# A change to a kernel

A Trainium2 kernel in raw Bass. Each change is traced through the code before it is run; then its result is given, and at the end why.

## The inputs

From the reference program:

~~~python
kernel_name = 'mk_vit_tower_cls_d2_tok_img1024_r4_108501'
~~~

The reference program's inputs, by name, type and shape:

~~~text
x: float32 [8, 1, 512, 256]
cls_tok: float32 [1, 1, 256]
L0_tok_w_qkv: float32 [768, 256]
L0_tok_b_qkv: float32 [768]
L0_tok_w_out: float32 [256, 256]
L0_tok_b_out: float32 [256]
L0_attn_W_alpha_w: float32 [256, 256]
L0_attn_W_alpha_b: float32 [256]
L0_attn_W_B_w: float32 [256, 256]
L0_attn_W_B_b: float32 [256]
L0_attn_W_C_w: float32 [256, 256]
L0_attn_W_C_b: float32 [256]
L0_attn_D_param: float32 [256]
L0_attn_ln_w: float32 [256]
L0_attn_ln_b: float32 [256]
L0_ffn_w1: float32 [1024, 256]
L0_ffn_conv_w: float32 [1024, 1, 3]
L0_ffn_conv_b: float32 [1024]
L0_ffn_w2: float32 [256, 1024]
L1_attn_W_in: float32 [1024, 256]
L1_attn_conv_w: float32 [512, 1, 4]
L1_attn_conv_b: float32 [512]
L1_attn_A_log: float32 [512, 16]
L1_attn_W_dt: float32 [512, 64]
L1_attn_b_dt: float32 [512]
L1_attn_W_B: float32 [16, 256]
L1_attn_W_C: float32 [16, 256]
L1_attn_W_out: float32 [256, 512]
L1_ffn_w_gate: float32 [1024, 256]
L1_ffn_w_up: float32 [1024, 256]
L1_ffn_w_down: float32 [256, 1024]
~~~

## The kernel

This version passes the check below. Parts that the changes do not touch are left out, as marked.

~~~python
from contextlib import ExitStack
import numpy as np
import concourse.bass as bass
from concourse import mybir
F32 = mybir.dt.float32
BF16 = mybir.dt.bfloat16
ALU = mybir.AluOpType
ACT = mybir.ActivationFunctionType
AX_X = mybir.AxisListType.X
RADD = bass.bass_isa.ReduceOp.add
B, S, D = 8, 512, 256
T = S + 1
P = 128
KT = D // P
H, HD = 16, 16
HG = 4
NG = H // HG
QT = S // P
HID = 1024
HT = HID // P
DI, NS, DTR = 512, 16, 64
DT = DI // P
PAIR = 2
# ... lines 24 to 29 left out
BANK = 512
ROWS_MAX = 6 * HD
KROWS = ROWS_MAX + 2
# ... lines 33 to 35 left out
_n = 0
for _name, _k in (("bq", 2), ("bk", 2), ("bo", 2), ("lnw", 2), ("lnb", 2), ("ba", 2), ("bB", 2), ("bC", 2),
                  ("Dp", 2), ("cls", 2), ("cw", 3 * HT), ("cb", HT), ("mw", 4 * DT), ("mb", DT), ("bdt", DT),
                  ("alog", DT * NS)):
    VEC[_name] = _n
    _n += _k
NVEC = _n
SETUP_POOL = 6
SETUP_DVE = 6 + 5 + 2 + 15 + 1
DVE_TILES = 5
POOL_F = (1, 2, 4, 5, 7)
# ... lines 47 to 53 stand in the diff
    mine = [k for k in range(HT) if (k in shared) == (c in shared)]
    return p * len(mine) + mine.index(c) + 1
Q_STEPS = (3, 3, 4, 5)
# ... lines 57 to 62 stand in the diff
        for p in range(PAIR):
            order.extend((n, p) for n in names)
    def ln(q):
        each(f"mean{q}")
        each(f"var{q}")
    def quantiser(q):
        if q % 2:
            each(f"T{q}", f"I{q}", f"S{q}")
        else:
            each(f"T{q}")
            each(f"I{q}", f"S{q}")
    order.extend((n, 0) for n in QK_ORDER)
# ... lines 75 to 83 left out
    for s in range(PAIR * HT + CONV_LAG):
        if s < PAIR * HT:
            order.append((f"f{s % HT}", s // HT))
        if s >= CONV_LAG and (s - CONV_LAG) % HT in PE_CONV:
            order.append((f"v{(s - CONV_LAG) % HT}c", (s - CONV_LAG) // HT))
    quantiser(1)
    each("g0", "g1")
    ln(3)
    each(*[f"d{c}" for c in range(DT)])
    each("bc")
    each(*[f"x{c}" for c in range(DT)])
# ... lines 95 to 105 stand in the diff
for _i, _f in enumerate(plan_fills()):
    if _f:
        FILLS[_f] = (_i % 4, sum(1 for _s, _ in FILLS.values() if _s == _i % 4))
NFILL = [sum(1 for s, _ in FILLS.values() if s == k) for k in range(4)]
NGRP = PAIR * NG
# ... lines 111 to 148 left out
def build(nc, x, w, scratch, out):
    with ExitStack() as ctx:
        def sb(name, shape, dt=F32):
            return ctx.enter_context(nc.sbuf_tensor(name, shape, dt))
        signals = []
        def signal(name):
            signals.append(ctx.enter_context(nc.semaphore(name)))
            return signals[-1]
# ... lines 157 to 160 left out
        w1 = sb("w1", [P, KT, HID], BF16); w2 = sb("w2", [P, HT, D], BF16)
        wg = sb("wg", [P, KT, HID], BF16); wu = sb("wu", [P, KT, HID], BF16); wd = sb("wd", [P, HT, D], BF16)
        wx = sb("wx", [P, KT, DI]); wz = sb("wz", [P, KT, DI])
        wdt = sb("wdt", [P, DI])
        wbc = sb("wbc", [P, KT, 96])
        wout = sb("wout", [P, DT, D])
        vec = sb("vec", [P, NVEC])
        aneg = sb("aneg", [P, DT * NS])
        sel = sb("sel", [96, 32], BF16)
        ones96 = sb("ones96", [96, P], BF16)
# ... lines 171 to 176 stand in the diff
        eps = sb("eps", [P, 1]); eps_sq = sb("eps_sq", [P, 1])
        wsum = sb("wsum", [P, 8]); wtot = sb("wtot", [P, 8]); wscale = sb("wscale", [P, 8])
        winv = sb("winv", [P, 8])
        tok = sb("tok", [P, PAIR, 5, len(CHUNKS)])
        hres = sb("hres", [P, PAIR, KT, T])
        onorm = sb("onorm", [P, NG, S])
        osb = sb("osb", [P, S]); lsum = sb("lsum", [P, S])
        negmax = sb("negmax", [P, 2, HG * QT])
        nm_rows = sb("nm_rows", [HG * QT, 2, P], BF16)
# ... lines 186 to 222 left out
        def mid2(p, n):
            o = p * 4 * DT * T + n * KT * T
            return mid[:, o:o + KT * T].rearrange("p (c t) -> p c t", c=KT)
        def mid1(p, n):
            o = p * 4 * DT * T + n * T
            return mid[:, o:o + T]
        def mid4(p, n):
            o = p * 4 * DT * T + n * DT * T
            return mid[:, o:o + DT * T].rearrange("p (c t) -> p c t", c=DT)
        def mid_bf(p, n, c):
            o = p * 4 * DT * T + n * KT * T
            return mid[:, o:o + c * T // 2 + c % 2].bitcast(BF16)[:, 0:c * T].rearrange("p (c t) -> p c t", c=c)
# ... lines 235 to 249 left out
        psum = ctx.enter_context(nc.psum_tensor("psum", [P, 8 * BANK], F32))
        def slot(name, p, rows=P):
            s, _ = FILLS[name, p]
            o = s * 2 * BANK + BANK - SPLIT
            return psum[0:rows, o:o + T]
        def flat_slot(name, p):
            s, _ = FILLS[name, p]
            return psum[:, s * 2 * BANK:s * 2 * BANK + BANK]
        def chunk(name, p, c):
            s, _ = FILLS[name, p]
# ... lines 260 to 272 left out
        y_psum = psum[:, 0:4 * BANK].rearrange("p (c t) -> p c t", c=DT)
        c_psum = psum[:, 6 * BANK:7 * BANK]
        b_psum = psum[:, 7 * BANK:8 * BANK]
# ... lines 276 to 279 left out
        pe_done, act_done, dve_done, pool_done = (
            ctx.enter_context(nc.semaphore(f"{n}_done")) for n in ("pe", "act", "dve", "pool"))
# ... lines 282 to 289 left out
        full = [signal(f"slot{k}_full") for k in range(4)]
# ... lines 291 to 313 left out
        ln_centered = signal("ln_centered")
        ln_squared = signal("ln_squared")
        ln_rstd = signal("ln_rstd")
        ln_normed = signal("ln_normed")
        affine = signal("affine")
# ... lines 319 to 330 left out
        q_ready = signal("q_ready")
# ... lines 332 to 356 left out
        first_state = signal("first_state")
# ... lines 358 to 360 left out
        b_copied = signal("b_copied")
        b_pool = signal("b_pool")
        tail_pool = signal("tail_pool")
        tail_dve = signal("tail_dve")
        y_tail = signal("y_tail")
        scanned = signal("scanned")
# ... lines 367 to 372 stand in the diff
        g_dve = signal("g_dve")
        g_silu = signal("g_silu")
        prod = signal("prod")
        prod_abs = signal("prod_abs")
# ... lines 377 to 389 left out
        def q_of(q, p):
            return q * PAIR + p + 1
        def ln_of(q, p):
            return q_of(max(q - 1, 0), p)
# ... lines 394 to 398 left out
            return q_step(q, p, 4 if q == 3 else 2)
        readers = {}
        for p in range(PAIR):
            for k, name in enumerate(QK_ORDER):
# ... lines 403 to 409 stand in the diff
                readers[f"S{q}", p] = (rows_copied, 2 * q_of(q, p))
            for c in range(2):
                readers[f"v{c}", p] = (v_ready, 2 * p + c + 1)
                readers[f"a{c}", p] = (alpha_ready, 2 * p + c + 1)
                readers[f"u{c}", p] = (u_ready, 2 * p + c + 1)
# ... lines 415 to 421 stand in the diff
                readers[f"f{c}", p] = (f_copied if c in POOL_F else f_dve, tile_count(POOL_F, p, c))
                readers[f"G{c}", p] = (g_copied if c in POOL_G else g_dve, tile_count(POOL_G, p, c))
                readers[f"U{c}", p] = (prod, HT * p + c + 1)
            for c in range(DT):
                readers[f"x{c}", p] = (m_tap, 3 * (DT * p + c) + 3)
                readers[f"z{c}", p] = (z_silu, DT * p + c + 1)
                readers[f"d{c}", p] = (sp_pre, DT * p + c + 1)
            readers["bc", p] = (bc_split, 6 * p + 2)
        in_slot = {place: key for key, place in FILLS.items()}
        def wait_full(eng, name, p):
            s, n = FILLS[name, p]
            eng.wait_ge(full[s], n + 1)
        block = ctx.enter_context(nc.Block())
        @block.sync
        def _(sp):
# ... lines 437 to 451 left out
            def turn(i, last):
                def stack_heads(j):
                    def rows(dst, slots, k, part):
                        o = j % 2 * (P // 2)
                        for n, which in enumerate(slots):
                            if which == part:
                                sp.dma_start(dst[HD * n:HD * n + HD, HG * j:HG * j + HG, :],
                                             parts[0][o:o + P // 2, part, QK_PLACE[k]]).then_inc(stacked0[j], 16)
# ... lines 460 to 503 left out
                for p in range(PAIR):
                    sp.wait_ge(h_ready, 2 * PAIR + 2 * p + 2)
                    sp.dma_start(out[i * PAIR + p].rearrange("k p t -> p k t"), hres[:, p]).then_inc(stored, 16)
# ... lines 507 to 517 left out
        def _(pe):
# ... lines 519 to 521 left out
            def turn_products(i):
                def slot_free(name, p):
                    s, n = FILLS[name, p]
                    if n:
                        sig, k = readers[in_slot[s, n - 1]]
                        pe.wait_ge(sig, k)
                def fill(name, p, products, rows=P):
                    slot_free(name, p)
                    o = slot(name, p, rows)
                    for a, b in ((0, SPLIT), (SPLIT, T)):
                        for n, (lhs, rhs) in enumerate(products):
                            mm = nc.tensor.matmul(o[:, a:b], lhs, rhs[:, a:b], start=(n == 0),
                                                  stop=(n == len(products) - 1))
                    mm.then_inc(full[FILLS[name, p][0]], 1)
# ... lines 536 to 541 left out
                def convolve(p, c):
                    slot_free(f"v{c}c", p)
                    o, f = slot(f"v{c}c", p), padded(p, c)
                    for a, b in ((0, SPLIT), (SPLIT, T)):
                        for k in range(3):
                            mm = nc.tensor.matmul(o[:, a:b], tap(c, k), f[:, a + k:b + k], start=(k == 0), stop=(k == 2))
                    mm.then_inc(full[FILLS[f"v{c}c", p][0]], 1)
                def layer_norm(q, stream):
                    for p in range(PAIR):
                        if q == 2:
# ... lines 552 to 559 stand in the diff
                        fill(f"mean{q}", p, [(mean_w[:, :], stream(p)[:, k]) for k in range(KT)])
                    for p in range(PAIR):
                        pe.wait_ge(ln_squared, ln_of(q, p))
                        sq = big_sq(p) if q == 3 else mid2(p, 2)
                        fill(f"var{q}", p, [(mean_w[:, :], sq[:, k]) for k in range(KT)])
                def token_maxima(q, pairs=range(PAIR)):
                    for p in pairs:
                        if q % 2 == 0 and p == 0:
                            warm(f"T{q}", p, WARM[f"T{q}"])
                        elif q % 2 and p == 1:
                            warm(f"T{q}", p, WARM[f"T{q}_1"])
                        if q == 3:
                            pe.wait_ge(prod_max, (HT - 1) * (p + 1))
                        else:
                            pe.wait_ge(absmax_part, q_of(q, p))
                        slot_free(f"T{q}", p)
                        for c, (t0, n) in enumerate(CHUNKS):
                            mm = nc.tensor.transpose(chunk(f"T{q}", p, c)[0:n, :], mid1(p, 6)[:, t0:t0 + n], ident[:, :])
# ... lines 578 to 584 stand in the diff
                            slot_free(f"{name}{q}", p)
                            o = slot(f"{name}{q}", p)
                            for c, (t0, n) in enumerate(CHUNKS):
                                mm = nc.tensor.matmul(o[:, t0:t0 + n], tok[0:n, p, which, c:c + 1].broadcast_to([n, P]),
                                                      ident[0:n, 0:n], start=True, stop=True)
                            mm.then_inc(full[FILLS[f"{name}{q}", p][0]], 1)
                def heads_product(name, p):
                    slot_free(name, p)
                    wt, c = (wq if name[0] == "q" else wk), int(name[1])
                    for k in range(KT):
                        mm = nc.tensor.matmul(flat_slot(name, p), wt[:, k, c * P:(c + 1) * P], xin[:, p, k],
                                              start=(k == 0), stop=(k == KT - 1))
                    mm.then_inc(full[FILLS[name, p][0]], 1)
                def v_product(p, c):
                    slot_free(f"v{c}", p)
                    o = flat_slot(f"v{c}", p).rearrange("p (t e) -> p t e", t=2)
                    for t in range(2):
                        q0 = (2 * c + t) * P
                        for k in range(KT):
                            mm = nc.tensor.matmul(o[:, t], xin[:, p, k, q0:q0 + P], wv[:, k],
                                                  start=(k == 0), stop=(k == KT - 1))
                    mm.then_inc(full[FILLS[f"v{c}", p][0]], 1)
# ... lines 607 to 617 left out
                def shifted(h, t):
# ... lines 619 to 626 left out
                    mm = nc.tensor.matmul(st_unit(v)[:, t % 2], k_stack[0:KROWS, h % H, t * P:(t + 1) * P],
                                          q_stack[0:KROWS, h % H, :], start=True, stop=True)
                    if t % 2:
                        mm.then_inc(st_full, 1)
                def values(g, t):
# ... lines 632 to 635 left out
                    for j in range(HG):
                        mm = nc.tensor.matmul(pv_bank[32 * j:32 * j + 32, :], vaug[:, g // NG, t, HG * (g % NG) + j],
# ... lines 638 to 640 left out
                def project_group(p, c, g):
                    mm = nc.tensor.matmul(unit(("O", p, c)), wo[:, g, c * P:(c + 1) * P], normed(NG * p + g),
# ... lines 643 to 717 left out
                for p in range(PAIR):
                    pe.wait_ge(q_ready, q_of(1, p))
# ... lines 720 to 723 left out
                for p in range(PAIR):
                    pe.wait_ge(ln_normed, q_of(3, p))
# ... lines 726 to 743 left out
                def spread_b(k):
                    if k:
                        pe.wait_ge(b_copied, k)
                    spread_row(k, k % NS, b_psum).then_inc(b_spread, 1)
                def spread_c(k):
# ... lines 749 to 752 left out
                    spread_row(k, NS + k % NS, c_psum).then_inc(c_spread, 1)
                def add_y(k):
                    n = k % NS
                    pe.wait_ge(hc_ready, k + 1)
                    if n == 0 and k:
                        pe.wait_ge(gated, k // NS)
                    for c in range(DT):
# ... lines 760 to 765 stand in the diff
                for k in range(PAIR * NS):
                    if k + 2 < PAIR * NS:
# ... lines 768 to 780 stand in the diff
                    else:
# ... lines 782 to 805 stand in the diff
                        fill(f"y{c}", p, [(wd[:, k, c * P:(c + 1) * P], mid_bf(p, 5, HT)[:, k]) for k in range(HT)])
                pe.wait_ge(res_scaled, 2 * PAIR + 1)
                keep_busy(flat_slot("y0", 0), WARM_END)
                for s in range(4):
                    pe.wait_ge(full[s], NFILL[s])
                pe.drain().then_inc(pe_done, 1)
            def first_products(turn):
# ... lines 813 to 815 left out
                for name in QK_ORDER:
                    wt, c = (wq if name[0] == "q" else wk), int(name[1])
                    for k in range(KT):
                        mm = nc.tensor.matmul(flat_slot(name, 0), wt[:, k, c * P:(c + 1) * P], xin[:, 0, k],
                                              start=(k == 0), stop=(k == KT - 1))
                    mm.then_inc(full[FILLS[name, 0][0]], 1)
# ... lines 822 to 827 left out
        def _(act):
            def run(o, a, func, **kw):
                return nc.scalar.activation(o, a, func, **kw)
            def load_ln_exp():
                nc.scalar.preload_act_table_set("natural_log_exp_and_others")
            act.wait_ge(weights_in, 16 * n_plain)
            act.wait_ge(setup_dve, 1)
            run(aneg[:, :], vec[:, VEC["alog"]:VEC["alog"] + DT * NS], ACT.Exp).then_inc(setup_act, 1)
            act.wait_ge(setup_dve, SETUP_DVE)
# ... lines 837 to 844 stand in the diff
                def layer_norm(q):
                    for p in range(PAIR):
                        act.wait_ge(ln_centered, ln_of(q, p))
                        xc = big_un(p) if q == 3 else mid2(p, 0)
                        sq = big_sq(p) if q == 3 else mid2(p, 2)
                        run(sq, xc, ACT.Square).then_inc(ln_squared, 1)
                    if q == 0:
                        rstd(0, "var0", 14, scale=1.0 + EPS, bias=eps_sq[:, 0:1])
                        rstd(1, "var0", 15, bias=eps[:, 0:1])
                    else:
                        rstd(q, f"var{q}", 14, bias=eps[:, 0:1])
                def rstd(n, name, row, **kw):
                    for p in range(PAIR):
                        wait_full(act, name, p)
                        run(mid1(p, row), slot(name, p), ACT.Ln, **kw).then_inc(ln_rstd, 1)
                    for p in range(PAIR):
                        act.wait_ge(ln_rstd, 2 * PAIR * n + p + 1)
                        run(mid1(p, row), mid1(p, row), ACT.Exp, scale=-0.5).then_inc(ln_rstd, 1)
                load_ln_exp()
                for p in range(PAIR):
                    for name, c in zip(QK_ORDER, QK_PLACE):
                        wait_full(act, name, p)
                        run(parts[p][:, 0, c], flat_slot(name, p), ACT.Identity,
                            bias=col("b" + name[0], int(name[1]))).then_inc(qk_high, 1)
                for k, c in enumerate(QK_PLACE):
                    act.wait_ge(qk_rest, 12 + k + 1)
                    run(parts[1][:, 1, c], qkf[:, 1, c], ACT.Copy).then_inc(qk_mid, 1)
                act.wait_ge(qk_low, 4)
                def exponentials(h, u):
# ... lines 874 to 879 left out
                    run(probs[:, h // HG % 2, h % HG, 2 * u:2 * u + 2], st_unit(v), ACT.Exp,
                        scale=HD ** -0.5).then_inc(probs_ready, 1)
                def copy_outputs(r):
# ... lines 883 to 885 left out
                    run(osb[:, :], pv_bank, ACT.Copy).then_inc(o_copied, 1)
                def invert_sums(r):
                    act.wait_ge(l_shuffled, r + 1)
                    run(normed(r), (lsum2 if r == 6 else lsum)[:, :], ACT.Ln).then_inc(l_inverse, 1)
                    act.wait_ge(l_inverse, 2 * r + 1)
                    run(normed(r), normed(r), ACT.Exp, scale=-1.0).then_inc(l_inverse, 1)
# ... lines 892 to 904 left out
                for p in range(PAIR):
                    act.wait_ge(ln_normed, q_of(0, p))
                    for c in range(KT):
                        run(mid2(p, 1)[:, c], mid2(p, 1)[:, c], ACT.Identity, bias=col("lnb", c),
                                      scale=col("lnw", c)).then_inc(affine, 1)
# ... lines 910 to 922 left out
                for s in range(PAIR * HT + 5):
# ... lines 924 to 928 left out
                    if 0 <= p < PAIR and c not in PE_CONV:
                        act.wait_ge(f_pool if c in POOL_F else f_dve, tile_count(POOL_F, p, c))
                        run(big8(p, 1)[:, c], big8(p, 0)[:, c], ACT.Identity, bias=col("cb", c),
                                     scale=col("cw", 3 * c + 1)).then_inc(f_mid, 1)
# ... lines 933 to 936 left out
                    elif 0 <= p < PAIR:
                        act.wait_ge(f_tap2, tile_count(PE_CONV, p, c))
                        run(big8(p, 1)[:, c], big8(p, 1)[:, c], ACT.Silu).then_inc(f_silu, 1)
# ... lines 940 to 942 left out
                for p in range(PAIR):
                    for c in range(DT):
                        wait_full(act, f"d{c}", p)
                        run(mid4(p, 2)[:, c], slot(f"d{c}", p), ACT.Identity, bias=col("bdt", c)).then_inc(sp_pre, 1)
                    act.wait_ge(sp_pre, DT * (p + 1))
                    run(mid4(p, 3), mid4(p, 2), ACT.Abs).then_inc(sp_act, 1)
                def first_tap(p, c):
                    wait_full(act, f"x{c}", p)
                    run(mid4(p, 0)[:, c], slot(f"x{c}", p), ACT.Identity, bias=col("mb", c),
                                  scale=col("mw", 4 * c + 3)).then_inc(m_tap0, 1)
                for p in range(PAIR):
                    act.wait_ge(sp_act, p + 1)
                    run(mid4(p, 3), mid4(p, 3), ACT.Exp, scale=-1.0).then_inc(sp_act, 1)
                for p in range(PAIR):
# ... lines 957 to 959 left out
                    run(big4(p, 0), mid4(p, 3), ACT.Ln, bias=1.0).then_inc(sp_act, 1)
                nc.scalar.preload_act_table(ACT.Silu)
                for c in range(DT):
                    first_tap(1, c)
                    act.wait_ge(m_tap, 3 * c + 3)
                    run(mid4(0, 0)[:, c], mid4(0, 0)[:, c], ACT.Silu).then_inc(m_silu, 1)
                for c in range(DT):
                    wait_full(act, f"z{c}", 0)
                    run(mid4(0, 1)[:, c], slot(f"z{c}", 0), ACT.Silu).then_inc(z_silu, 1)
                    act.wait_ge(m_tap, 3 * (DT + c) + 3)
                    run(mid4(1, 0)[:, c], mid4(1, 0)[:, c], ACT.Silu).then_inc(m_silu, 1)
                for c in range(DT):
                    wait_full(act, f"z{c}", 1)
                    run(mid4(1, 1)[:, c], slot(f"z{c}", 1), ACT.Silu).then_inc(z_silu, 1)
                load_ln_exp()
                act.wait_ge(first_full, 1)
                run(first[:, :, :].rearrange("p b r -> p (b r)"), c_psum[:, 0:PAIR * 32], ACT.Copy).then_inc(
# ... lines 977 to 979 left out
                def copy_b(k):
                    if k >= 2:
                        act.wait_ge(b_pool, k - 1)
                    act.wait_ge(b_used, k + 1)
                    run(b_row(k), b_psum, ACT.Copy).then_inc(b_copied, 1)
                copy_b(0)
# ... lines 986 to 993 stand in the diff
                                         scale=aneg[:, c * NS + n:c * NS + n + 1]).then_inc(decay, 1)
                            if c == 1:
                                if k >= 2:
                                    act.wait_ge(hc_ready, k - 1)
                                act.wait_ge(c_spread, k + 1)
# ... lines 999 to 1008 stand in the diff
                        run(big8(p, 0)[:, c], slot(f"G{c}", p), ACT.Copy).then_inc(g_copied, 1)
                    p, c = divmod(s - 2, HT)
                    if 0 <= p < PAIR:
                        act.wait_ge(g_pool if c in POOL_G else g_dve, tile_count(POOL_G, p, c))
                        run(big8(p, 0)[:, c], big8(p, 0)[:, c], ACT.Silu).then_inc(g_silu, 1)
                    p, c = divmod(s - 5, HT)
                    if 0 <= p < PAIR:
                        act.wait_ge(prod, HT * p + c + 1)
# ... lines 1017 to 1023 stand in the diff
        @block.vector
        def _(dve):
            V = nc.vector
            def affine2(o, a, s1, s2, op0, op1=ALU.bypass):
                return V.tensor_scalar(o, a, s1, s2, op0, op1)
            def over_channels(row, tiles=KT):
                return row.unsqueeze(1).broadcast_to([P, tiles, T])
            V.memset(eps[:, :], EPS).then_inc(setup_dve, 1)
            V.memset(eps_sq[:, :], EPS * EPS).then_inc(setup_dve, 1)
            V.memset(mean_w[:, :], 1.0 / D).then_inc(setup_dve, 1)
# ... lines 1034 to 1042 left out
            for n, raw in enumerate(raws):
                V.tensor_reduce(wsum[:, n:n + 1], raw, AX_X, ALU.add, apply_absolute_value=True).then_inc(setup_dve, 1)
# ... lines 1045 to 1052 left out
            for n, raw in enumerate(raws):
                affine2(raw, raw, winv[:, n:n + 1], ROUND, ALU.mult, ALU.add).then_inc(setup_dve, 1)
            done += len(raws)
            dve.wait_ge(setup_dve, done)
            for raw in raws:
                affine2(raw, raw, ROUND, 1.0, ALU.subtract, ALU.min).then_inc(setup_dve, 1)
# ... lines 1059 to 1068 left out
            with dve.Fori(0, TURNS) as i:
                dve.wait_ge(turn_start, i + 1)
                dve.nop(nofuse=True)
                def layer_norm(q, stream):
                    xc = [big_un(p) if q == 3 else mid2(p, 0) for p in range(PAIR)]
                    for p in range(PAIR):
                        wait_full(dve, f"mean{q}", p)
                        V.tensor_tensor(xc[p], stream(p), over_channels(slot(f"mean{q}", p)),
                                        ALU.subtract).then_inc(ln_centered, 1)
                    for p in range(PAIR):
                        dve.wait_ge(ln_rstd, 2 * PAIR * q + PAIR + p + 1)
                        o = mid2(p, 1) if q == 0 else xc[p]
                        V.tensor_tensor(o, xc[p], over_channels(mid1(p, 14)), ALU.mult).then_inc(ln_normed, 1)
                    if q == 0:
                        for p in range(PAIR):
                            dve.wait_ge(ln_rstd, 3 * PAIR + p + 1)
                            V.tensor_tensor(xc[p], xc[p], over_channels(mid1(p, 15)), ALU.mult).then_inc(ln_normed, 1)
# ... lines 1086 to 1099 left out
                def scales(q, p):
                    wait_full(dve, f"T{q}", p)
                    m, step, inv, scale, up = (tok[:, p, k] for k in range(5))
                    n_full = len(CHUNKS) - 1
                    V.tensor_reduce(m[:, 0:n_full], chunk(f"T{q}", p, slice(0, n_full)), AX_X, ALU.max).then_inc(
                        token_max, 1)
                    V.tensor_reduce(m[0:1, n_full:], chunk(f"T{q}", p, n_full)[0:1, :], AX_X, ALU.max).then_inc(
                        token_max, 1)
                    dve.wait_ge(token_max, 2 * q_of(q, p))
                    n = 0
                    def next_step(ins):
                        nonlocal n
                        ins.then_inc(q_scale, 1)
                        n += 1
                        dve.wait_ge(q_scale, q_step(q, p, n))
                    if q == 3:
                        next_step(V.tensor_tensor(m, m, up, ALU.mult))
                    next_step(affine2(step, m, 1e-5, 1.0 / QMAX, ALU.max, ALU.mult))
                    next_step(V.reciprocal(inv, step))
                    if q == 3:
                        next_step(V.tensor_tensor(inv, inv, up, ALU.mult))
                    assert q_step(q, p, n) == q_inverse(q, p)
                    if q == 2:
                        next_step(affine2(up, step, wscale[:, 3:4], None, ALU.mult))
                    k = (0, 1, 2, 4)[q]
                    next_step(affine2(scale, step, wscale[:, k:k + 1], None, ALU.mult))
                    assert n == Q_STEPS[q]
                def quantise(q, p, a, y, o):
                    dve.wait_ge(rows_copied, 2 * q_of(q, p) - 1)
                    V.tensor_tensor(y, a, over_channels(mid1(p, 8), KT), ALU.mult).then_inc(q_scaled, 1)
                    dve.wait_ge(q_scaled, q_of(q, p))
                    affine2(o, y, ROUND, ROUND, ALU.add, ALU.subtract).then_inc(q_ready, 1)
# ... lines 1132 to 1311 left out
                for p in range(PAIR):
# ... lines 1313 to 1317 left out
                    V.tensor_tensor(r1, ps, dst, ALU.subtract).then_inc(bc_split, 1)
# ... lines 1319 to 1322 left out
                    V.tensor_tensor(r2[64:96], r1[64:96], dst[64:96], ALU.subtract).then_inc(bc_split, 1)
# ... lines 1324 to 1328 left out
                for p in range(PAIR):
                    dve.wait_ge(sp_act, PAIR + p + 1)
                    affine2(big4(p, 1), mid4(p, 3), 1.0, 1.0, ALU.add, ALU.subtract).then_inc(sp_round, 1)
                for p in range(PAIR):
                    for c in range(DT):
# ... lines 1334 to 1336 left out
                        for n in range(1, 4):
                            if n > 1:
                                dve.wait_ge(m_tap, 3 * k + n - 1)
                            V.scalar_tensor_tensor(out=acc[:, n:T], in0=xp[:, 0:T - n], scalar=col("mw", 4 * c + 3 - n),
                                                            in1=acc[:, n:T], op0=ALU.mult, op1=ALU.add).then_inc(
                                                                m_tap, 1)
                for p in range(PAIR):
                    flat = mid4(p, 2).rearrange("p c t -> p (c t)")
                    dve.wait_ge(sp_sum, 2 * p + 2)
                    V.scalar_tensor_tensor(out=flat, in0=flat, scalar=0.0,
                                                       in1=big4(p, 1).rearrange("p c t -> p (c t)"),
                                                       op0=ALU.max, op1=ALU.add).then_inc(dt_ready, 1)
                dve.wait_ge(dt_ready, PAIR)
                def spread(k):
                    dve.wait_ge(b_spread, k + 1)
                    if k >= 3:
                        dve.wait_ge(hc_ready, k - 2)
                    m = b_dve(k)
                    V.tensor_tensor(st(0, k)[:, 0:m], mid4(k // NS, 3)[:, 0:m, 1:T],
                                    b_psum.unsqueeze(1).broadcast_to([P, m, S]), ALU.mult).then_inc(b_used, 1)
# ... lines 1357 to 1362 stand in the diff
                    dve.wait_ge(y_summed, k - 1)
# ... lines 1364 to 1369 stand in the diff
                                        ALU.mult).then_inc(gated, 1)
                dve.wait_ge(first_copied, 1)
                for p in range(PAIR):
                    V.tensor_tensor(bxc0[:, p], first[:, p, 0:NS], first[:, p, NS:2 * NS], ALU.mult).then_inc(
                        first_state, 1)
                dve.wait_ge(first_state, PAIR)
                V.tensor_reduce(s0[:, :], bxc0[:, :, :], AX_X, ALU.add).then_inc(first_state, 1)
                dve.wait_ge(dtx_ready, PAIR)
                dve.wait_ge(first_state, PAIR + 1)
                for p in range(PAIR):
                    x0 = mid4(p, 3)[:, :, 0]
                    V.tensor_tensor(b0[:, p], x0.unsqueeze(1).broadcast_to([P, NS, DT]),
                                    first[:, p, 0:NS].unsqueeze(2).broadcast_to([P, NS, DT]), ALU.mult).then_inc(
                                        first_state, 1)
                    V.scalar_tensor_tensor(out=mid4(p, 0)[:, :, 0], in0=x0, scalar=s0[:, p:p + 1],
                                           in1=mid4(p, 1)[:, :, 0], op0=ALU.mult, op1=ALU.mult).then_inc(first_state, 1)
                dve.wait_ge(first_state, 3 * PAIR + 1)
                spread(0)
                for k in range(PAIR * NS):
# ... lines 1389 to 1394 left out
                    for c in range(DT):
                        dve.wait_ge(decay, DT * k + c + 1)
                        if c == b_dve(k):
                            dve.wait_ge(b_pool, k + 1)
# ... lines 1399 to 1417 stand in the diff
                        wait_full(dve, f"G{c}", p)
                        V.tensor_tensor(big8(p, 0)[:, c], slot(f"G{c}", p), mid1(p, 9), ALU.mult).then_inc(g_dve, 1)
                    p, c = divmod(s - 3, HT)
                    if 0 <= p < PAIR:
                        wait_full(dve, f"U{c}", p)
                        dve.wait_ge(g_silu, HT * p + c + 1)
                        V.tensor_tensor(big8(p, 1)[:, c], slot(f"U{c}", p), big8(p, 0)[:, c], ALU.mult).then_inc(
                            prod, 1)
# ... lines 1426 to 1432 stand in the diff
                scale_tiles(3, 1)
                round_tiles(3, 1)
                add_ffn(1, "y")
                dve.wait_ge(h_ready, 4 * PAIR)
                dve.drain().then_inc(dve_done, 1)
        @block.gpsimd
        def _(pool):
# ... lines 1440 to 1452 left out
            with pool.Fori(0, TURNS) as i:
# ... lines 1454 to 1459 left out
                for k, c in enumerate(QK_PLACE):
                    pool.wait_ge(qk_mid, k + 1)
                    G.tensor_tensor(parts[1][:, 2, c], qkf[:, 1, c], parts[1][:, 1, c], ALU.subtract).then_inc(qk_low, 1)
                for g in range(DVE_NORM):
# ... lines 1464 to 1467 left out
                    G.tensor_scalar(lsum[:, :], lsum[:, :], -1.0, 2.0, ALU.mult, ALU.add).then_inc(o_steps, 1)
# ... lines 1469 to 1471 left out
                for p in range(PAIR):
                    if p == 0:
                        pool.wait_ge(pv_done, NGRP)
                    G.memset(mid2(p, 3)[:, :, 0:1], 0.0).then_inc(pads, 1)
# ... lines 1476 to 1594 left out
~~~

## The check

Each version is built for the chip and then run in the instruction-level simulator with its race detector on. The run must end, and the outputs must be finite and agree with the reference within bounds. A version can fail by a data race, a semaphore race, a deadlock, NaN or inf, wrong values, a read of memory that it has not written, or a refusal by the build. The simulator fills memory that was never written with NaN and refuses most reads of bytes that still belong to an earlier tile. The race detector takes semaphore waits and drains, with what follows from them, as order. Queue order serves between TensorE's matmuls and transposes, except in the row-tile case below; on another engine it does not order a compute instruction's write after an earlier compute instruction's read, whatever the distance. It also counts as data races, when nothing orders them, two engines on one PSUM bank and 32-partition quadrant, reads included; two matmuls from different row tiles of one tiling mode into one bank and quadrant; and two Pool instructions in which different Q7 cores both read or both write the same 16 partitions, the cores being counted from each operand's start partition. A wait on an engine's compute instruction covers its earlier compute instructions. Most reads of SBUF or PSUM bytes last written under another tensor's name are refused, padding included.

## Change 1, to the kernel above

~~~diff
--- before.py
+++ after.py
@@ -47,7 +47,7 @@
 POOL_G = (0, 2, 3, 5, 6)
 PE_CONV = (1, 2, 4, 7)
 CONV_LAG = 3
-WARM = {"affine": 20, "T0": 12, "I1_0": 10, "T1_1": 14, "I1_1": 6, "LN3": 8, "T2": 12, "I3_0": 10, "T3_1": 14, "I3_1": 6}
+WARM = {"affine": 20, "T0": 12, "I1_0": 10, "T1_1": 14, "I1_1": 6, "LN3": 8, "T2": 4, "T3_1": 14, "I3_1": 6}
 WARM_O = 4
 WARM_END = 8
 def tile_count(shared, p, c):
@@ -57,6 +57,12 @@
 QK_ORDER = ("q0", "k0", "q1", "k1")
 QK_PLACE = (0, 2, 1, 3)
 GU_ORDER = ["G0", "G1"] + [n for c in range(HT - 2) for n in (f"G{c + 2}", f"U{c}")] + [f"U{HT - 2}", f"U{HT - 1}"]
+BETWEEN = {4: (("T2", 1),), 8: (("I2", 1), ("S2", 1)), 16 + 5: (("T3", 0),), 16 + 8: (("I3", 0), ("S3", 0))}
+TAIL_FILLS = [("mean4", 0), ("w0", 1), ("var4", 0), ("w1", 1), ("T2", 0), ("mean4", 1), ("I2", 0), ("S2", 0), ("var4", 1)]
+for _n, _f in enumerate([(n, p) for p in range(PAIR) for n in GU_ORDER]):
+    TAIL_FILLS.extend(BETWEEN.get(_n, ()))
+    TAIL_FILLS.append(_f)
+AT_T2, AT_I2, AT_T3, AT_I3 = 2, 4, HT + 6, HT + 8
 def plan_fills():
     order = []
     def each(*names):
@@ -95,11 +101,9 @@
     each(*[f"z{c}" for c in range(DT)])
     while len(order) % 4 != 2:
         order.append(None)
-    each("w0", "w1")
-    ln(4)
-    quantiser(2)
-    each(*GU_ORDER)
-    quantiser(3)
+    order.extend(TAIL_FILLS)
+    quantiser_end = [("T3", 1), ("I3", 1), ("S3", 1)]
+    order.extend(quantiser_end)
     each("y0", "y1")
     return order
 FILLS = {}
@@ -171,6 +175,7 @@
         bc0 = sb("bc0", [96, PAIR, 32], BF16)
         first = sb("first", [P, PAIR, 32])
         b0 = sb("b0", [P, PAIR, NS, DT])
+        wy0 = sb("wy0", [P, PAIR * KT])
         bxc0 = sb("bxc0", [P, PAIR, NS]); s0 = sb("s0", [P, PAIR])
         ident = sb("ident", [P, P])
         mean_w = sb("mean_w", [P, P])
@@ -367,6 +372,10 @@
         hc_ready = signal("hc_ready")
         y_summed = signal("y_summed")
         gated = signal("gated")
+        w_full = signal("w_full")
+        w_copied = signal("w_copied")
+        w_first_full = signal("w_first_full")
+        w_first = signal("w_first")
         h3_ready = signal("h3_ready")
         g_copied = signal("g_copied")
         g_pool = signal("g_pool")
@@ -403,7 +412,7 @@
                 readers[name, p] = (qk_rest, 12 + k + 1 if p else 3 * k + 1)
             for q in (0, 2, 3, 4):
                 readers[f"mean{q}", p] = (ln_centered, ln_of(q, p))
-                readers[f"var{q}", p] = (ln_rstd, 2 * PAIR * max(q, 1) + p + 1)
+                readers[f"var{q}", p] = (ln_rstd, 2 * PAIR * max(q, 1) + (2 * p if q == 4 else p) + 1)
             for q in range(4):
                 readers[f"T{q}", p] = (token_max, 2 * q_of(q, p))
                 readers[f"I{q}", p] = (rows_copied, 2 * q_of(q, p) - 1)
@@ -415,7 +424,7 @@
                 readers[f"c{c}", p] = (h1_part, 2 * p + c + 1)
                 readers[f"g{c}", p] = (res_scaled, 2 * p + c + 1)
                 readers[f"y{c}", p] = (res_scaled, 2 * PAIR + 2 * p + c + 1)
-                readers[f"w{c}", p] = (h3_ready, 2 * p + c + 1)
+                readers[f"w{c}", p] = (h3_ready, 3 * p + c + 2)
             for c in range(HT):
                 if c in PE_CONV:
                     readers[f"v{c}c", p] = (f_silu, HT * p + c + 1)
@@ -552,8 +561,6 @@
                             pe.wait_ge(h1_ready, 2 * p + 2)
                         elif q == 3:
                             pe.wait_ge(h_ready, 2 * p + 2)
-                        elif q == 4:
-                            pe.wait_ge(h3_ready, 2 * p + 2)
                         else:
                             pe.wait_ge(cls_ready, p + 1)
                             pe.wait_ge(unit_free, UNITS["O", p, 1] + 1)
@@ -578,7 +585,7 @@
                         mm.then_inc(full[FILLS[f"T{q}", p][0]], 1)
                 def token_rows(q, pairs=range(PAIR)):
                     for p in pairs:
-                        if q % 2:
+                        if f"I{q}_{p}" in WARM:
                             warm(f"I{q}", p, WARM[f"I{q}_{p}"])
                         for name, which, step in (("I", 2, q_inverse(q, p)), ("S", 3, q_step(q, p, Q_STEPS[q]))):
                             pe.wait_ge(q_scale, step)
@@ -760,6 +767,20 @@
                         mm = nc.tensor.matmul(y_psum[:, c], ident[:, :], st(1, k)[:, c], start=(n == 0),
                                               stop=(n == NS - 1))
                     mm.then_inc(y_summed, 1)
+                def project_first():
+                    pe.wait_ge(first_state, 3 * PAIR + 1)
+                    for p in range(PAIR):
+                        for c in range(KT):
+                            for k in range(DT):
+                                mm = nc.tensor.matmul(y_psum[:, 0, KT * p + c:KT * p + c + 1],
+                                                      wout[:, k, c * P:(c + 1) * P], mid4(p, 0)[:, k, 0:1],
+                                                      start=(k == 0), stop=(k == DT - 1))
+                    mm.then_inc(w_first_full, 1)
+                def project(o, p, c):
+                    for k in range(DT):
+                        mm = nc.tensor.matmul(o, wout[:, k, c * P:(c + 1) * P], mid4(p, 0)[:, k, 1:T],
+                                              start=(k == 0), stop=(k == DT - 1))
+                    return mm
                 spread_b(0)
                 spread_c(0)
                 spread_b(1)
@@ -768,13 +789,20 @@
                         spread_b(k + 2)
                     if k + 1 < PAIR * NS:
                         spread_c(k + 1)
+                    if k == 0:
+                        project_first()
+                    if k == 1:
+                        pe.wait_ge(w_first, 1)
+                    if k >= PAIR * NS - 2:
+                        c = k - (PAIR * NS - 2)
+                        if c:
+                            pe.wait_ge(w_copied, 1)
+                        else:
+                            pe.wait_ge(b_copied, NS * PAIR)
+                            pe.wait_ge(gated, PAIR - 1)
+                        project(b_psum, 0, c).then_inc(w_full, 1)
                     if k:
                         add_y(k - 1)
-                pe.wait_ge(gated, PAIR - 1)
-                pe.wait_ge(scanned, DT * NS * PAIR)
-                def project(p, c):
-                    fill(f"w{c}", p, [(wout[:, k, c * P:(c + 1) * P], mid4(p, 0)[:, k]) for k in range(DT)])
-                project(0, 0)
                 for n, c in enumerate(TAIL_ORDER):
                     if c < TAIL_DVE:
                         pe.wait_ge(tail_pool, c + 1)
@@ -782,24 +810,40 @@
                         pe.wait_ge(tail_dve, c - TAIL_DVE + 1)
                     nc.tensor.matmul(y_psum[:, c], ident[:, :], st(1, PAIR * NS - 1)[:, c], start=False,
                                      stop=True).then_inc(y_tail, 1)
+                def mean4(p):
+                    pe.wait_ge(h3_ready, 3 * p + 3)
+                    fill("mean4", p, [(mean_w[:, :], hres[:, p, k]) for k in range(KT)])
+                def variance4(p):
+                    pe.wait_ge(ln_squared, ln_of(4, p))
+                    fill("var4", p, [(mean_w[:, :], mid2(p, 2)[:, k]) for k in range(KT)])
+                def project_last(c):
+                    slot_free(f"w{c}", 1)
+                    project(flat_slot(f"w{c}", 1), 1, c).then_inc(full[FILLS[f"w{c}", 1][0]], 1)
+                pe.wait_ge(scanned, DT * NS * PAIR)
+                mean4(0)
                 pe.wait_ge(c_copied, NS * PAIR)
-                pe.wait_ge(b_copied, NS * PAIR)
                 pe.wait_ge(tail_dve, DT - TAIL_DVE)
-                project(0, 1)
                 pe.wait_ge(gated, PAIR - 1 + DT)
-                project(1, 0)
-                project(1, 1)
-                layer_norm(4, lambda p: hres[:, p])
-                token_maxima(2)
-                token_rows(2)
-                for p in range(PAIR):
-                    pe.wait_ge(q_ready, q_of(2, p))
-                    for name in GU_ORDER:
+                project_last(0)
+                variance4(0)
+                project_last(1)
+                token_maxima(2, (0,))
+                mean4(1)
+                token_rows(2, (0,))
+                variance4(1)
+                for p in range(PAIR):
+                    for n, name in enumerate(GU_ORDER):
+                        for part, b in BETWEEN.get(2 * HT * p + n, ()):
+                            if part[0] == "T":
+                                token_maxima(int(part[1]), (b,))
+                            elif part[0] == "I":
+                                token_rows(int(part[1]), (b,))
+                        if n == 0:
+                            pe.wait_ge(q_ready, q_of(2, p))
                         wt, c = (wg if name[0] == "G" else wu), int(name[1])
                         fill(name, p, [(wt[:, k, c * P:(c + 1) * P], mid_bf(p, 1, 2)[:, k]) for k in range(KT)])
-                for p in range(PAIR):
-                    token_maxima(3, (p,))
-                    token_rows(3, (p,))
+                token_maxima(3, (1,))
+                token_rows(3, (1,))
                 for p in range(PAIR):
                     pe.wait_ge(q_ready, q_of(3, p))
                     for c in range(KT):
@@ -837,8 +881,8 @@
             with act.Fori(0, TURNS) as i:
                 act.wait_ge(turn_start, i + 1)
                 act.nop(nofuse=True)
-                def copy_rows(q):
-                    for p in range(PAIR):
+                def copy_rows(q, pairs=range(PAIR)):
+                    for p in pairs:
                         for n, name in enumerate(("I", "S")):
                             wait_full(act, f"{name}{q}", p)
                             run(mid1(p, 8 + n), slot(f"{name}{q}", p), ACT.Copy).then_inc(rows_copied, 1)
@@ -986,8 +1030,14 @@
                 for p in range(PAIR):
                     for n in range(NS):
                         k = NS * p + n
+                        if k == 1:
+                            act.wait_ge(w_first_full, 1)
+                            run(wy0[:, :], y_psum[:, 0, 0:PAIR * KT], ACT.Copy).then_inc(w_first, 1)
                         for c in range(DT):
                             j = DT * k + c
+                            if k == PAIR * NS - 1 and c == DT - 1:
+                                act.wait_ge(w_full, 1)
+                                run(mid1(0, 10)[:, 1:T], b_psum, ACT.Copy).then_inc(w_copied, 1)
                             if j >= 2:
                                 act.wait_ge(scanned, j - 1)
                             run(a_psum(j), mid4(p, 2)[:, c, 1:T], ACT.Exp,
@@ -999,10 +1049,25 @@
                                 run(c_row(k), c_psum, ACT.Copy).then_inc(c_copied, 1)
                                 if k + 1 < PAIR * NS:
                                     copy_b(k + 1)
-                layer_norm(4)
+                def squares4(p):
+                    act.wait_ge(ln_centered, ln_of(4, p))
+                    run(mid2(p, 2), mid2(p, 0), ACT.Square).then_inc(ln_squared, 1)
+                def rstd4(p):
+                    wait_full(act, "var4", p)
+                    run(mid1(p, 14), slot("var4", p), ACT.Ln, bias=eps[:, 0:1]).then_inc(ln_rstd, 1)
+                    act.wait_ge(ln_rstd, 8 * PAIR + 2 * p + 1)
+                    run(mid1(p, 14), mid1(p, 14), ACT.Exp, scale=-0.5).then_inc(ln_rstd, 1)
+                squares4(0)
+                rstd4(0)
+                squares4(1)
+                copy_rows(2, (0,))
+                rstd4(1)
                 nc.scalar.preload_act_table(ACT.Silu)
-                copy_rows(2)
                 for s in range(PAIR * HT + 5):
+                    if s == AT_I2:
+                        copy_rows(2, (1,))
+                    if s == AT_I3:
+                        copy_rows(3, (0,))
                     p, c = divmod(s, HT)
                     if s < PAIR * HT and c in POOL_G:
                         wait_full(act, f"G{c}", p)
@@ -1017,7 +1082,7 @@
                         if c >= 3:
                             act.wait_ge(prod_max, (HT - 1) * p + c - 2)
                         run(mid1(p, 4 + c % 2) if c else mid1(p, 6), big8(p, 1)[:, c], ACT.Abs).then_inc(prod_abs, 1)
-                copy_rows(3)
+                copy_rows(3, (1,))
                 act.wait_ge(g_silu, HT * PAIR)
                 act.wait_ge(rows_copied, 2 * n_q)
                 act.drain().then_inc(act_done, 1)
@@ -1357,6 +1422,11 @@
                 def gate(p):
                     dve.wait_ge(y_summed, NS * (p + 1))
                     V.tensor_tensor(mid4(p, 0)[:, :, 1:T], y_psum, mid4(p, 1)[:, :, 1:T], ALU.mult).then_inc(gated, 1)
+                def add_first(p):
+                    V.tensor_tensor(hres[:, p, :, 0], hres[:, p, :, 0], wy0[:, KT * p:KT * p + KT], ALU.add).then_inc(
+                        h3_ready, 1)
+                def add_output(p, c, a):
+                    V.tensor_tensor(hres[:, p, c, 1:T], hres[:, p, c, 1:T], a, ALU.add).then_inc(h3_ready, 1)
                 def finish_scan():
                     k = PAIR * NS - 1
                     dve.wait_ge(c_copied, k + 1)
@@ -1364,6 +1434,12 @@
                     for c in range(TAIL_DVE, DT):
                         dve.wait_ge(scanned, DT * k + c + 1)
                         V.tensor_tensor(st(1, k)[:, c], st(0, k)[:, c], c_psum, ALU.mult).then_inc(tail_dve, 1)
+                    dve.wait_ge(w_first, 1)
+                    add_first(0)
+                    dve.wait_ge(w_copied, 1)
+                    add_output(0, 0, mid1(0, 10)[:, 1:T])
+                    dve.wait_ge(w_full, 2)
+                    add_output(0, 1, b_psum)
                     for n, c in enumerate(TAIL_ORDER):
                         dve.wait_ge(y_tail, n + 1)
                         V.tensor_tensor(mid4(PAIR - 1, 0)[:, c, 1:T], y_psum[:, c], mid4(PAIR - 1, 1)[:, c, 1:T],
@@ -1399,19 +1475,33 @@
                         V.tensor_tensor_scan(st(0, k)[:, c], a_psum(DT * k + c), st(0, k)[:, c], b0[:, p, n, c:c + 1],
                                              ALU.mult, ALU.add).then_inc(scanned, 1)
                 finish_scan()
-                for p in range(PAIR):
-                    for c in range(KT):
-                        wait_full(dve, f"w{c}", p)
-                        V.tensor_tensor(hres[:, p, c], hres[:, p, c], slot(f"w{c}", p), ALU.add).then_inc(h3_ready, 1)
-                layer_norm(4, lambda p: hres[:, p])
-                for p in range(PAIR):
+                def centre4(p):
+                    wait_full(dve, "mean4", p)
+                    V.tensor_tensor(mid2(p, 0), hres[:, p], over_channels(slot("mean4", p)), ALU.subtract).then_inc(
+                        ln_centered, 1)
+                def normalise4(p):
+                    dve.wait_ge(ln_rstd, 8 * PAIR + 2 * p + 2)
+                    V.tensor_tensor(mid2(p, 0), mid2(p, 0), over_channels(mid1(p, 14)), ALU.mult).then_inc(ln_normed, 1)
                     dve.wait_ge(ln_normed, q_of(4, p))
                     absmax(2, p, mid2(p, 0))
-                for p in range(PAIR):
-                    scales(2, p)
-                for p in range(PAIR):
-                    quantise(2, p, mid2(p, 0), mid2(p, 2), mid_bf(p, 1, 2))
+                centre4(0)
+                add_first(1)
+                wait_full(dve, "w0", 1)
+                add_output(1, 0, flat_slot("w0", 1))
+                normalise4(0)
+                wait_full(dve, "w1", 1)
+                add_output(1, 1, flat_slot("w1", 1))
+                scales(2, 0)
+                centre4(1)
+                quantise(2, 0, mid2(0, 0), mid2(0, 2), mid_bf(0, 1, 2))
+                normalise4(1)
                 for s in range(PAIR * HT + 6):
+                    if s == AT_T2:
+                        scales(2, 1)
+                    if s == AT_I2 + 1:
+                        quantise(2, 1, mid2(1, 0), mid2(1, 2), mid_bf(1, 1, 2))
+                    if s == AT_T3:
+                        scales(3, 0)
                     p, c = divmod(s, HT)
                     if s < PAIR * HT and c not in POOL_G:
                         dve.wait_ge(rows_copied, 2 * q_of(2, p))
@@ -1426,7 +1516,6 @@
                     p, c = divmod(s - 6, HT)
                     if 0 <= p < PAIR and c:
                         running_max(p, c)
-                scales(3, 0)
                 scale_tiles(3, 0)
                 scales(3, 1)
                 round_tiles(3, 0)
~~~

### Trace

1. Hunks in order.
- WARM: drops I3_0, T2 becomes 4.
- BETWEEN, TAIL_FILLS, AT_*: new slot order and interleave points; plan_fills takes them.
- New SBUF wy0 [P,4]; new semaphores w_full, w_copied, w_first_full, w_first.
- readers: var4 and w counts.
- layer_norm loses its q == 4 wait; the warm condition is changed.
- PE: project_first (bank 0), project into b_psum (bank 7) at k = 30, 31, then mean4, variance4, project_last, and T/I/S fills between the G/U fills.
- ACT: copy_rows by pair, wy0 copy, b_psum copy to mid1(0,10), squares4/rstd4, copy_rows at s = 4 and 16.
- DVE: add_first/add_output, centre4/normalise4, scales at s = 2 and 14, quantise at s = 5.

2. Is project_first legal and ordered? It waits `first_state, 3 * PAIR + 1` = 7; DVE raises 2 + 1 + 4 = 7, the last four including column 0 of mid4(p,0). DVE had waited first_copied, which ACT raises after its z reads, so slot 0's earlier PSUM reads are covered. Four groups share bank 0, each finishing before the next `start=True`; the Trainium skill's PSUM page says such a start clears bits, not data, so finished columns survive. ACT copies wy0 after w_first_full, and PE waits w_first at k == 1 before add_y(0) overwrites the bank. wy0 is written before add_first reads it. Closed.

3. Does ACT at k = 1 block PE? PE reaches project_first after spread_b(2), which needs b_copied 2, raised at ACT k = 0, c = 1. The body of spread_c is only partly printed. On the printed lines no cycle appears.

4. b_psum at k = 30: the last spread_b was spread_b(31), at k = 29. `b_copied, NS * PAIR` = 32 comes from copy_b(31), which itself waits b_used 32, so both readers have finished. gated 1 orders mid4(0,0). At k = 31 PE waits w_copied 1, raised by ACT at j = 127 after w_full 1; ACT's preceding wait is scanned 125, the scan of j = 124, which needs neither add_y(30) nor the second project. DVE reads the second product after w_full 2. No cycle there.

5. Does mid1(0,10) overwrite live data? It spans 10T..11T, tile 2 of mid4(0,2), pair 0's dt. Its decay reads ended by k = 15, and later waits on scanned cover those exponentials. Other aliases of this region are in lines left out; nothing printed conflicts.

6. Slots of the tail start at index 2 mod 4: mean4,0→2; w0,1→3; var4,0→0; w1,1→1; T2,0→2; mean4,1→3; I2,0→0; S2,0→1; var4,1→2. mean4(0) covers banks 4-5 and waits scanned 128 and h3_ready 3 (add_first, two add_outputs). w0,1 uses bank 6 after c_copied 32 and the tail_dve wait. var4,0 and w1,1 use banks 0-1 and 2 after gated 5. mean4(1) spans banks 6-7 and waits h3_ready 6, covering DVE's read of b_psum. PE issues these fills in that order.

7. Counts: h3_ready runs 1..3 for pair 0 and 4..6 for pair 1; readers w0,1 = 5 and w1,1 = 6 agree. ln_rstd reaches 16 before q = 4, then 17, 18, 19, 20; var4 readers are 17 and 19, ACT's own waits 17 and 19, normalise4's 18 and 20. rows_copied goes 9,10 / 11,12 / 13,14 / 15,16 in ACT's new order. All match.

8. First interleave: T2,1 stands before G/U index 4 and waits absmax_part 6, raised before the DVE loop. DVE reaches scales(2,1) at s = 2 needing only G1,0 (index 1). I2,1 before index 8 needs those scales. ACT's copy at s = 4 comes after G0, G2, G3 (indices 0, 2, 4), all before 8. No cycle.

9. Second interleave: can T3,0 be issued at its place? GU_ORDER is G0 G1 G2 U0 G3 U1 G4 U2 G5 U3 G6 U4 G7 U5 U6 U7, indices 0..15. Key 16 + 5 = 21 is p = 1, n = 5: T3,0 is called after G3,1 (index 20) and before U1,1 (21) and G4,1 (22). token_maxima(3, (0,)) runs `pe.wait_ge(prod_max, (HT - 1) * (p + 1))`, that is 7.

10. Who raises prod_max to 7? DVE's loop has `p, c = divmod(s - 6, HT)`, `if 0 <= p < PAIR and c: running_max(p, c)`. Tiles c = 1..7 of pair 0 fall at s = 7..13, so the seventh comes at s = 13. ACT's reuse wait `(HT - 1) * p + c - 2` from c = 3 on fits one increment per tile from c = 1.

11. Can DVE reach the end of s = 13? At s = 12, divmod gives p = 1, c = 4. POOL_G is (0, 2, 3, 5, 6), so 4 is DVE's, and it runs `wait_full(dve, f"G{c}", p)` for G4,1: index 22, behind T3,0 in PE's queue. The same iteration's s - 3 = 9 gives p = 1, c = 1 and waits for U1,1: index 21, also behind T3,0. At s = 11 the needs are U0,1 (19), issued, so DVE passes it and has raised prod_max only for s = 7..11, value 5, plus nothing at s = 12 since running_max stands last.

12. Could anything else break the chain? The full semaphore of G4,1's slot rises only from PE fills, and wait_full asks for G4,1's own ordinal, which earlier fills in that slot cannot supply. PE is in order on its matmuls and sits at a semaphore wait. So PE waits prod_max 7 with 5 available, and DVE waits for G4,1. The cycle PE → DVE → PE holds on every schedule. ACT's copy_rows(3,(0,)) at s = 16 and DVE's scales(3, 0) at s = 14 come later.

13. Weighing: the scan-time projections, bank reuse and counts close on printed lines. The T3,0 placement gives a certain circular wait in the first turn, before any output is stored. The forecast is a deadlock.

Verdict before the run: it deadlocks (chance of passing: 4 in 100).

### Result

The version deadlocked.

~~~text
DeadlockException: Deadlock detected!
simulate(): machine quiescent with 21 timeline(s) still parked — deadlock:
  core 0 I-2326: parked on SemWait { wait: SyncWait { sync_type: semaphore, id: 213, ant_name: Some("prod_max"), wait_mode: sem_ge_imm, wait_value: Some(7), wait_reg: None }, receive_overhead_ns: 12 }
  core 0 I-5589: parked on SemWait { wait: SyncWait { sync_type: semaphore, id: 114, ant_name: Some("slot1_full"), wait_mode: sem_ge_imm, wait_value: Some(34), wait_reg: None }, receive_overhead_ns: 8 }
  core 0 I-6921: parked on SemWait { wait: SyncWait { sync_type: semaphore, id: 114, ant_name: Some("slot1_full"), wait_mode: sem_ge_imm, wait_value: Some(33), wait_reg: None }, receive_overhead_ns: 7 }
[cut]
~~~

## Trying a fix

Steps 9 to 12 already found this fault: `prod_max` with wait value 7 is PE's wait before T3,0. The two parked `slot1_full` waits, for 34 and 33, are likely consumers of later fills. A repair that moves only fills must issue U2,1, index 23, before T3,0, and keep G6,1 no later than three fills after I3,0.

~~~diff
--- before.py
+++ after.py
@@ -58,5 +58,5 @@
 QK_PLACE = (0, 2, 1, 3)
 GU_ORDER = ["G0", "G1"] + [n for c in range(HT - 2) for n in (f"G{c + 2}", f"U{c}")] + [f"U{HT - 2}", f"U{HT - 1}"]
-BETWEEN = {4: (("T2", 1),), 8: (("I2", 1), ("S2", 1)), 16 + 5: (("T3", 0),), 16 + 8: (("I3", 0), ("S3", 0))}
+BETWEEN = {4: (("T2", 1),), 8: (("I2", 1), ("S2", 1)), 16 + 8: (("T3", 0),), 16 + 11: (("I3", 0), ("S3", 0))}
 TAIL_FILLS = [("mean4", 0), ("w0", 1), ("var4", 0), ("w1", 1), ("T2", 0), ("mean4", 1), ("I2", 0), ("S2", 0), ("var4", 1)]
 for _n, _f in enumerate([(n, p) for p in range(PAIR) for n in GU_ORDER]):
~~~

DVE at s = 13 needs U2,1, now issued ahead of T3,0, so prod_max reaches 7 and scales(3, 0) at s = 14 follows. I3,0 reuses T3,0's slot after token_max 14. ACT reaches s = 16 with G6,1 already issued, and U5,1 and U6,1 then reuse the row slots. Fills from G7,1 on keep their slots. The remaining risk is a race that the deadlock hid, likely in an alias or a Pool line left out. Chance of passing: 74 in 100.

The patched version passed the check.

The pass confirms that T3,0 can be issued after U2,1 and that the row fills no longer close a cycle. The patch cures the fault and keeps the interleave, giving up three places of T3,0's and I3,0's earlier issue. The two moves were not run apart, so neither is proven alone. The forecast's left-out aliases and Pool lines were a guess; the simulator found no race there, and the patched version was not run on a chip.

## Why change 1 failed

PE waits for `prod_max` 7 before it issues T3,0, and U1,1 and G4,1 stand behind that wait. DVE raises the seventh count at s = 13 but stops at s = 12 on G4,1. The two `slot1_full` waits fit this: at the old keys G4,1 and G5,1 are successive fills of slot 1, which DVE awaits at s = 12 and ACT at s = 13. The Trainium skill's page on debugging hangs lists unsatisfiable waits as a cause, so a chip would hang too (not run). Before the change, both T3 fills stood after every G and U fill.

A second cycle lies behind the first (not run alone). At the old key `16 + 8`, I3,0 takes slot 3, and G6,1 is that slot's next fill. G6,1 would wait for `rows_copied` from ACT at s = 16, while ACT at s = 14 waits for G6,1. At `16 + 11`, G6,1 is issued before I3,0. The next fills in the slots of I3,0 and S3,0 are U5,1 and U6,1, and ACT needs neither before its copy. The rule is that neither a slot's next fill nor any fill behind it in PE's order may be one that has to be consumed before the reader frees the slot.

The trace in hindsight. The forecast of a deadlock was right. Steps 9 to 11 decided it. Step 11 leaves U2,1 aside, which DVE would need at s = 13; it is also behind T3,0. Step 12 says that ACT's copy at s = 16 comes later but does not test I3,0's slot reuse by G6,1, so it misses the second cycle; the patched version does not have it. Step 10 rested on the left-out body of `running_max`, and step 3 on a partly printed `spread_c`. The first run, which hung, does not settle the race freedom of the new projections; the patched version, which keeps those lines, settles it for the simulator.

To carry over. When a fill is inserted into an in-order PE stream, list every fill that its producer's engines must receive before they raise the awaited count. Do the same for the next fill that reuses its slot and the reader that frees it. In both cases every fill on the list must be issued ahead of PE's wait.
